# A change to a kernel

A Trainium2 kernel in raw Bass. Each change is traced through the code before it is run; then its result is given, and at the end why.

## The inputs

The reference program's inputs, by name, type and shape:

~~~text
x: float32 [8, 128, 256]
ctx_2048: float32 [8, 128, 256]
mask_BxS2_bk0: bool [8, 128]
L0_attn_W_attn: float32 [256, 768]
L0_attn_W_proj: float32 [256, 256]
L0_attn_lambda_q1: float32 [256]
L0_attn_lambda_k1: float32 [256]
L0_attn_lambda_q2: float32 [256]
L0_attn_lambda_k2: float32 [256]
L0_xattn_W_fc: float32 [256, 256]
L0_xattn_b_fc: float32 [256]
L0_xattn_W_q: float32 [256, 256]
L0_xattn_b_q: float32 [256]
L0_xattn_W_k: float32 [256, 256]
L0_xattn_b_k: float32 [256]
L0_xattn_W_v: float32 [256, 256, 1, 1]
L0_xattn_b_v: float32 [256]
L0_ffn_ln1_w: float32 [256]
L0_ffn_ln2_w: float32 [256]
L0_ffn_kv_d_w: float32 [256, 64]
L0_ffn_q_d_w: float32 [256, 64]
L0_ffn_k_u_w: float32 [64, 128]
L0_ffn_v_u_w: float32 [64, 256]
L0_ffn_q_u_w: float32 [64, 128]
L0_ffn_rope_k_w: float32 [256, 128]
L0_ffn_rope_q_w: float32 [64, 128]
L0_ffn_o_w: float32 [256, 256]
L0_ffn_sh_gate: float32 [256, 128]
L0_ffn_sh_up: float32 [256, 128]
L0_ffn_sh_down: float32 [128, 256]
L0_ffn_r_gate: float32 [7, 256, 128]
L0_ffn_r_up: float32 [7, 256, 128]
L0_ffn_r_down: float32 [7, 128, 256]
L0_ffn_router_w: float32 [256, 7]
L0_ffn_router_b: float32 [7]
L1_attn_Wq: float32 [256, 256]
L1_attn_Wk: float32 [256, 256]
L1_attn_Wv: float32 [256, 256]
L1_attn_Wo: float32 [256, 256]
L1_attn_gamma: float32 [16]
L1_attn_beta: float32 [16]
L1_ffn_router_w: float32 [64, 256]
L1_ffn_gate_up_proj: float32 [64, 128, 256]
L1_ffn_down_proj: float32 [64, 256, 64]
L1_ffn_shared_gate_w: float32 [64, 256]
L1_ffn_shared_up_w: float32 [64, 256]
L1_ffn_shared_down_w: float32 [256, 64]
L1_ffn_shared_expert_gate_w: float32 [1, 256]
~~~

## The kernel

This version passes the check below. Parts that the changes do not touch are left out, as marked.

~~~python
from contextlib import ExitStack
import numpy as np
import concourse.bass as bass
from concourse import mybir
F32 = mybir.dt.float32
BF16 = mybir.dt.bfloat16
F32R = mybir.dt.float32r
I32 = mybir.dt.int32
U8 = mybir.dt.uint8
ALU = mybir.AluOpType
ACT = mybir.ActivationFunctionType
AX_X = mybir.AxisListType.X
P = 128
NB = 8
D = 256
KC = D // P
GROUPS = 2
GB = NB // GROUPS
# ... lines 19 to 22 left out
LAT = 64
# ... lines 24 to 28 left out
C_ID, C_TRI, C_NEG, C_COS, C_SIN, C_MASK, C_SEL, C_PAR, C_PICK = 0, 128, 256, 384, 512, 640, 644, 646, 648
C_END = 650
WEIGHTS = {
    "w0_qk": KC * 512, "w0_v": KC * D, "w0_o": KC * D,
    "wx_fc": KC * D, "wx_q": KC * D, "wx_k": KC * D, "wx_v": KC * D,
    "wm_lat": KC * P, "wm_kx": KC * D, "wm_kr": KC * D, "wm_up": 3 * D, "wm_qr": D, "wm_o": KC * D,
# ... lines 35 to 39 left out
class Phase:
    total = {}
    def __init__(self, name, fires, turns=NB):
        self.name, self.fires = name, fires
        self.base = dict(Phase.total)
        for s, n in fires.items():
            Phase.total[s] = Phase.total.get(s, 0) + n * turns
def build(nc, t_in, out):
    Phase.total = {}
    common = {"xt_ps": 1, "xt_sb": 1}
    attn = dict(common, v_ps=1, va_sb=1, mv_sb=1, s_ps=2, o_ps=1, ou_sb=1, on_ps=1, rec=1, o_sb=1, z_sb=1)
    norm = dict(bst=1, bag=1, bve=1, bpw=1, x_out=1)
    soft = dict(attn, mx=2, mt_ps=1, mt_sb=1, st_ps=1, exp=2)
    proj = dict(ot_ps=1, ot_sb=1, pr_ps=1)
    ATTN0 = Phase("attn0", dict(soft, **norm, k_ps=1, q_ps=1, qk_a=1, **proj))
    XATTN0 = Phase("xattn0", dict(soft, **norm, fc_ps=1, rc_sb=1, rf_ps=1, rf_sb=1, k_ps=1, q_ps=1, rn_ps=1, qk_a=1, xbv=1, x_ref=1))
    MLA0 = Phase("mla0", dict(soft, rms_e=1, rms_p=1, xc0=1, xcur=1, lat_ps=1, lat_sb=1, rot_ps=1, qk_ps=1, rope_a=1, rope_b=1,
                              k_sb=1, q_sb=1, hsq=1, hms=1, hpw=1, hn=1, xh=1, **proj))
    ROUTE0 = Phase("route0", dict(rt_ps=1, rt_sb=1, ht_m=1, ht_h=1, ht=1, lg_ps=1, lg_sb=1))
    RULE0 = Phase("rule0", dict(lg_e=1, r1=1, r2=1, r3=8, r4=1, r5=1, r6=1, cb=1, cbt_ps=2, cbt_sb=2), turns=1)
    MOE0 = Phase("moe0", dict(bst=8, bag=8, bve=2, bpw=2, x_out=8), turns=1)
    ATTN1 = Phase("attn1", dict(attn, **norm, fm_g=1, fm_b=1, fm_s=1, fm_c=1, fm_q=1, fm_v=1, fm_e=1, fm_p=1, fm_r=1, fm_y=1, yt_ps=1,
                                qk_ps=1, qk_a=1, sub=2, exp=2, ze=1, **proj))
    XATTN1 = Phase("xattn1", dict(xt_ps=2, xt_sb=2, s_ps=1, mxr=1, mx=1, exp=1, pt_ps=1, pt_a=1, pr_ps=2, rec=1, rv=1,
                                  z_sb=4, bst=4, bag=4, bve=1, bpw=1, x_out=4), turns=GROUPS)
    ROUTE1 = Phase("route1", dict(rt_ps=2, rt_sb=2, ht_m=1, ht_h=1, ht=1, lg_ps=1, lg_sb=1), turns=GROUPS)
    RULE1 = Phase("rule1", dict(lg_e=1, r1=4, r2=1, r3=1, r4=1, r5=1, r6=1, r7=1, cb=1, cbt_ps=1, cbt_sb=1), turns=GROUPS)
    MOE1 = Phase("moe1", dict(bst=8, bag=8, bve=2, bpw=2, x_out=8), turns=1)
    ctx = ExitStack()
    with ctx:
        def sb(name, shape, dt=F32):
            return ctx.enter_context(nc.sbuf_tensor(name, shape, dt))
        def sem(name):
            return ctx.enter_context(nc.semaphore(name))
# ... lines 74 to 80 left out
        W = {n: sb(n, [P, c]) for n, c in WEIGHTS.items()}
        R = {n: sb("row_" + n, [P, c]) for n, c in ROWS.items()}
        CONST = sb("CONST", [P, C_END])
# ... lines 84 to 98 left out
        xcur = sb("xcur", [P, D])
        junk_a = sb("junk_a", [P, D])
        xT = sb("xT", [P, KC, P])
        rtT = sb("rtT", [P, KC, P])
        rT = sb("rT", [P, 2 * KC, P])
        latT = sb("latT", [P, P])
        stat = sb("stat", [P, 2, KC, P])
        raw = sb("raw", [P, KC, P])
        rope1 = sb("rope1", [P, 2 * KC, P])
        rope2 = sb("rope2", [P, 2 * KC, P])
# ... lines 109 to 157 left out
        blkh = [sb(f"blkh{k}", [P, BLK], F32R) for k in range(2)]
        blkl = [sb(f"blkl{k}", [P, BLK], F32R) for k in range(2)]
        S = ctx.enter_context(nc.psum_tensor("S", [P, 2048], F32))
        T = [ctx.enter_context(nc.psum_tensor(f"T{k}", [P, 512], F32)) for k in range(2)]
        M = ctx.enter_context(nc.psum_tensor("M", [P, 512], F32))
# ... lines 163 to 168 stand in the diff
        sems = {n: sem("s_" + n) for n in names}
        s_x0, s_x1, s_ctxt, s_ctx, s_cst, s_row = sem("s_x0"), sem("s_x1"), sem("s_ctxt"), sem("s_ctx"), sem("s_cst"), sem("s_row")
        s_w = {n: sem("s_w_" + n) for n in ("a", "b", "c", "d", "e")}
        s_wlam, s_wk, s_wq = sem("s_wlam"), sem("s_wk"), sem("s_wq")
        s_pick = sem("s_pick")
# ... lines 174 to 181 left out
        WGROUP = {"w0_v": "a", "w0_o": "a", "wx_fc": "b", "wx_q": "b", "wx_k": "b", "wx_v": "b",
                  "cols": "b", "wm_lat": "c", "wm_kx": "c", "wm_kr": "c", "wm_up": "c", "wm_qr": "c", "wm_o": "c",
                  "w_rt0": "d", "w1_qk": "e", "w1_v": "e", "w1_o": "e", "w_rt1": "e"}
        NW = {g: 16 * sum(1 for v in WGROUP.values() if v == g) for g in "abcde"}
        def wait(eng, ph, s, i, k=0, past=False):
            per = ph.fires.get(s, 0)
            if per == 0 and (k or not (isinstance(i, int) or past)):
                return
            if per == 0:
                i = 0
            v = ph.base.get(s, 0) + per * i + k
            if isinstance(v, int) and v <= 0:
                return
            eng.wait_ge(sems[s], v)
# ... lines 196 to 200 left out
        def router(old):
            if old and old[0] is MLA0:
                return (ROUTE0, old[1])
# ... lines 204 to 211 left out
        READ_BANKS = ((M[:, :], OB[:, :]), (T[1][:, :], sbank(3)))
        RT_BANKS = ((T[0][:, :], sbank(0)), (sbank(2), sbank(3)))
        LG_BANKS = (M, T[0])
        def wv(n, k=KC):
            return W[n][:, :].rearrange("p (k n) -> p k n", k=k)
# ... lines 217 to 220 left out
        t0 = T[0][:, :].rearrange("p (k t) -> p k t", t=P)
        t1 = T[1][:, :].rearrange("p (k t) -> p k t", t=P)
# ... lines 223 to 238 left out
        def _(sp):
            sp.dma_start(CONST[:, :], t_in["consts"]).then_inc(s_cst, 16)
            sp.dma_start(X[:, 0:2, :], t_in["x"].rearrange("b t d -> t b d")[:, 0:2, :]).then_inc(s_x0, 16)
            sp.dma_start(W["lams"][:, :], t_in["lams"]).then_inc(s_wlam, 16)
            for part, s_part in ((1, s_wk), (0, s_wq)):
                cut = slice(part * D, part * D + D)
                sp.dma_start(wv("w0_qk")[:, :, cut], t_in["w0_qk"].rearrange("p (k n) -> p k n", k=KC)[:, :, cut]).then_inc(s_part, 16)
            def weights(g):
                for n, gg in WGROUP.items():
                    if gg == g:
                        sp.dma_start(W[n][:, :], t_in[n]).then_inc(s_w[g], 16)
# ... lines 250 to 254 left out
            for n in ROWS:
                sp.dma_start(R[n][:, :], t_in["row_" + n].to_broadcast([P, ROWS[n]])).then_inc(s_row, 16)
# ... lines 257 to 260 left out
            sp.dma_start(MKU[:, :], t_in["mask"].to_broadcast([P, NB * P // 4])).then_inc(s_mk, 16)
            def moe(name, which):
# ... lines 263 to 267 left out
                def load_b(n, slot):
                    def spread(e, p0, np_):
                        row = dr[e:e + 1, :] if isinstance(e, int) else dr[bass.ds(e, 1), :]
                        sp.dma_start(wb[slot][p0:p0 + np_, :], row.to_broadcast([np_, NB * P])).then_inc(s_wb[slot], 16)
# ... lines 272 to 307 left out
        def blocks(eng, m, split, unit, early=False, low=None):
            u0, n_blocks = m["u0"], m["n"]
            def block(n, u, slot, k, nxt):
                if nxt and early:
                    split(*nxt)
                unit(0, u, slot, k)
                if nxt and not early:
                    split(*nxt)
                if nxt and low:
                    low(*nxt)
# ... lines 318 to 322 left out
            for n in range(2 * ((n_blocks - 2) // 2) + 1, n_blocks):
                nxt = (n + 1, (n + 1) % 2, (n + 1) // 2 + 1) if n + 1 < n_blocks else None
                block(n, u0 + 2 * n, n % 2, n // 2 + 1, nxt)
        def walk(turn, eng, start=None, rule=None, experts=None, last=None, early=None, readout=None):
            for name, chain in (("moe0", [ATTN0, XATTN0, MLA0]), ("moe1", [ATTN1])):
                seq = [(ph, i) for ph in chain for i in range(NB)]
                def batch(n):
                    return seq[n] if 0 <= n < len(seq) else None
# ... lines 331 to 337 stand in the diff
                elif start is not None:
                    start(m)
                if rule is not None:
                    rule(m["rule"])
                if experts is not None:
# ... lines 343 to 346 left out
        def _(pool):
# ... lines 348 to 358 left out
            def power(ph, i, s_in, s_out_, out_, in_, n=1):
                wait(pool, ph, s_in, i, 1)
                pool.tensor_tensor(out_, in_, neghalf[:, 0:n], ALU.pow).then_inc(sems[s_out_], 1)
            def a0(ph, i):
                if "rms_p" in ph.fires:
                    power(ph, i, "rms_e", "rms_p", rms[:, 2:3], rms[:, 1:2])
            def low(ph, i):
                wait(pool, ph, "ht_m", i, 1)
                dst = HTl[:, :, i, :] if isinstance(i, int) else HTl[:, :, bass.ds(i, 1), :]
                apart(pool, "pool")
                pool.tensor_tensor(dst, rtT[:, :, :], xm[:, :, :], ALU.subtract).then_inc(sems["ht"], 1)
            def plus_bias(ph, i):
# ... lines 371 to 373 left out
                wait(pool, ATTN0, "x_out", i, 1)
                apart(pool, "pool")
                pool.tensor_tensor(X[:, i, :], X[:, i, :], R["bv"][:, :], ALU.add).then_inc(sems["xbv"], 1)
            def d2(ph, i):
                if "bve" in ph.fires:
                    power(ph, i, "bve", "bpw", rstd[:, :], bve[:, :])
                if ph is MLA0:
                    power(ph, i, "hms", "hpw", hrm[:, 2:3], hrm[:, 1:2])
                    wait(pool, ph, "hpw", i, 1)
                    apart(pool, "pool")
                    pool.tensor_tensor(H[:, i, :], z[:, :], hrm[:, 2:3].to_broadcast([P, D]), ALU.mult).then_inc(sems["hn"], 1)
            def last(ph):
                for h in range(2):
# ... lines 387 to 399 stand in the diff
                for g in range(GROUPS):
                    power(XATTN1, g, "bve", "bpw", rstd8[:, group(g)], bve8[:, group(g)], GB)
            walk(turn, pool, last=last, readout=readout)
        @block.scalar
        def _(act):
# ... lines 405 to 409 left out
            def square(ph, i):
                wait(act, XATTN0, "x_out", i, 1)
                wait(act, ph, "rms_e", i)
                apart(act, "act")
                act.activation(junk_a[:, :], X[:, i, :], ACT.Square, accum_out=rms[:, 0:1]).then_inc(sems["xc0"], 1)
            def scaled(ph, i):
                wait(act, ph, "rms_p", i, 1)
                wait(act, ph, "xt_ps", i)
                apart(act, "act")
                act.activation(xcur[:, :], X[:, i, :], ACT.Copy, scale=rms[:, 2:3]).then_inc(sems["xcur"], 1)
            def x_t(ph, i):
                if i == 0 and ph is XATTN0:
                    act.wait_ge(s_w["b"], NW["b"])
                wait(act, ph, "xt_ps", i, 1)
                src = M[:, 0:D].rearrange("p (k t) -> p k t", k=KC)
                if ph.name in XT_SCALE:
                    for k in range(KC):
                        ins = act.activation(xT[:, k, :], src[:, k, :], ACT.Copy, scale=col(XT_SCALE[ph.name] + k))
                    ins.then_inc(sems["xt_sb"], 1)
                else:
                    act.activation(xT[:, :, :], src, ACT.Copy).then_inc(sems["xt_sb"], 1)
# ... lines 431 to 435 left out
            def k_pairs(ph, i):
                if ph is ATTN0:
                    wait(act, ph, "k_ps", i, 1)
                    wait(act, ph, "st_ps", i - 1)
                    head_pairs(i, t0[:, KC:2 * KC, :])
                if ph is MLA0:
                    wait(act, ph, "k_sb", i, 1)
                    wait(act, ph, "st_ps", i - 1)
                    head_pairs(i, raw[:, :, :])
                if ph is XATTN0:
                    wait(act, ph, "k_ps", i, 1)
# ... lines 447 to 452 left out
            def q_stat(ph, i):
                wait(act, ph, "q_ps", i, 1)
# ... lines 455 to 459 left out
                act.activation(stat[:, i % 2, :, :], t0[:, 0:KC, :], ACT.Copy, scale=qscale[:, 0:1]).then_inc(sems["qk_a"], 1)
            def context_features(ph, i):
                wait(act, ph, "fc_ps", i, 1)
                wait(act, ph, "v_ps", i)
# ... lines 464 to 472 left out
            def latent(ph, i):
                wait(act, ph, "lat_ps", i, 1)
                wait(act, ph, "v_ps", i)
                act.activation(latT[:, :], M[:, 256:256 + P], ACT.Copy).then_inc(sems["lat_sb"], 1)
            def values(ph, i):
                if i == 0:
                    act.wait_ge(s_pinit, N_INIT)
                wait(act, ph, "v_ps", i, 1)
                wait(act, ph, "o_ps", i - 1)
                act.activation(VA[:, i % 2, :, 0:HD], M[:, 256:512].rearrange("p (h d) -> p h d", h=NH), ACT.Copy).then_inc(sems["va_sb"], 1)
            def y(ph, i):
# ... lines 484 to 486 left out
                act.activation(stat[:, i % 2, :, :], t1[:, KC:2 * KC, :], ACT.Copy).then_inc(sems["qk_a"], 1)
            def weigh(ph, i, h):
# ... lines 489 to 493 left out
                else:
                    wait(act, ph, "st_ps", i, 1)
                    wait(act, ph, "o_ps", i)
                    act.activation(PT[:, hs, :], S[:, 1024 * h:1024 * h + 1024].rearrange("p (h t) -> p h t", h=8), ACT.Exp,
                                   scale=1.0 if ph is ATTN0 else 0.25).then_inc(sems["exp"], 1)
# ... lines 499 to 523 left out
            def rule(ph):
                if ph is RULE0:
                    n = E0
                    wait(act, ROUTE0, "lg_sb", NB)
# ... lines 528 to 559 left out
            def maps(now, before, after):
                if after:
                    x_t(*after)
                if now:
                    y(*now)
                if before:
                    weigh(*before, 1)
                if before and not now:
# ... lines 568 to 571 left out
                    values(*after)
                    map_square(*after)
                if before:
                    o_t(*before)
                if now:
# ... lines 577 to 602 stand in the diff
                    token_features(*after)
                if now:
                    weigh(*now, 0)
                if router(old):
                    router_xt(*router(old))
                if now:
                    weigh(*now, 1)
                if router(old):
# ... lines 611 to 616 stand in the diff
                               ACT.Copy).then_inc(sems[sb_], 1)
            def first_group():
                for h in range(2):
                    pair_tokens(XATTN1, "xt_ps", "xt_sb", X_BANKS, 0, h)
                load_table(ACT.Exp, 2)
# ... lines 622 to 657 left out
        def _(dve):
            dve.wait_ge(s_cst, 16)
            dve.tensor_copy(identb[:, :], ident).then_inc(s_init, 1)
            dve.tensor_copy(negb[:, :], CONST[:, C_NEG:C_NEG + P]).then_inc(s_init, 1)
            dve.memset(ones[:, :], 1.0).then_inc(s_lam, 1)
            dve.tensor_copy(pick[:, :, :], CONST[:, C_PICK:C_PICK + KC].unsqueeze(2).to_broadcast([P, KC, P])).then_inc(s_pick, 1)
            dve.tensor_scalar(negbT[:, :], tri, -1.0, -NEG, ALU.add, ALU.mult).then_inc(s_pick, 1)
            dve.wait_ge(s_wlam, 16)
            lr = W["lams"][:, :].rearrange("p (a k) -> p a k", a=4)
            dve.tensor_tensor(lamp[:, 0, :], lr[:, 0, :], lr[:, 1, :], ALU.mult).then_inc(s_lam, 1)
            dve.tensor_tensor(lamp[:, 1, :], lr[:, 2, :], lr[:, 3, :], ALU.mult).then_inc(s_lam, 1)
            dve.wait_ge(s_lamp, 1)
            dve.tensor_reduce(lam[:, 0:2], OB[:, 0:2 * KC].rearrange("p (a k) -> p a k", a=2), AX_X, ALU.add).then_inc(s_lam, 1)
# ... lines 671 to 674 left out
            dve.tensor_scalar(lam[:, 5:6], lam[:, 4:5], 0.2, -c8, ALU.add, ALU.mult).then_inc(s_init, 1)
            dve.wait_ge(s_init, 3)
            dve.scalar_tensor_tensor(qscale[:, :], in0=CONST[:, C_SEL + 1:C_SEL + 2], scalar=lam[:, 5:6],
                                     in1=CONST[:, C_SEL:C_SEL + 1], op0=ALU.mult, op1=ALU.add).then_inc(s_lam, 1)
            def a0(ph, i):
                if "rms_e" in ph.fires:
                    wait(dve, ph, "xc0", i, 1)
                    wait(dve, ph, "rms_p", i)
                    dve.tensor_scalar(rms[:, 1:2], rms[:, 0:1], 1.0 / D, EPS, ALU.mult, ALU.add).then_inc(sems["rms_e"], 1)
            def reference_features(ph, i):
                wait(dve, ph, "rn_ps", i, 1)
                wait(dve, ph, "st_ps", i - 1)
                dve.tensor_tensor(stat[:, i % 2, :, :], t1[:, KC:2 * KC, :],
                                  W["cols"][:, QB:QB + KC].unsqueeze(2).to_broadcast([P, KC, P]), ALU.add).then_inc(sems["qk_a"], 1)
                wait(dve, ph, "xbv", i, 1)
                dve.tensor_tensor(X[:, i, :], T[1][:, 0:D], X[:, i, :], ALU.add).then_inc(sems["x_ref"], 1)
            def rope(ph, i):
                for s, tb, cc, dst in ((1, t1, C_SIN, rope2), (0, t0, C_COS, rope1)):
                    wait(dve, ph, "qk_ps" if s == 0 else "rot_ps", i, 1)
                    dve.tensor_tensor(dst[:, :, :], tb, CONST[:, cc:cc + P].unsqueeze(1).to_broadcast([P, 2 * KC, P]),
                                      ALU.mult).then_inc(sems["rope_a" if s == 0 else "rope_b"], 1)
                wait(dve, ph, "rope_a", i, 1)
                wait(dve, ph, "rope_b", i, 1)
                wait(dve, ph, "mv_sb", i)
                wait(dve, ph, "st_ps", i - 1)
                dve.tensor_tensor(raw[:, :, :], rope1[:, KC:2 * KC, :], rope2[:, KC:2 * KC, :], ALU.add).then_inc(sems["k_sb"], 1)
                dve.tensor_tensor(stat[:, i % 2, :, :], rope1[:, 0:KC, :], rope2[:, 0:KC, :], ALU.add).then_inc(sems["q_sb"], 1)
            def bits(ph, i):
                wait(dve, ph, "rt_sb", i, 1)
                wait(dve, ph, "ht_h", i)
                wait(dve, ph, "ht", i)
                dve.tensor_scalar(xm[:, :, :].bitcast(I32), rtT[:, :, :].bitcast(I32), HIGH, None,
                                  ALU.bitwise_and).then_inc(sems["ht_m"], 1)
            def logits(ph, i):
                if i == 0:
                    dve.wait_ge(s_row, 16 * len(ROWS))
                wait(dve, ph, "lg_ps", i, 1)
                dve.tensor_tensor(lg0[:, i, :], T[1][:, 256:256 + E0], R["rb"][:, :], ALU.add).then_inc(sems["lg_sb"], 1)
            def feature_map(ph, i, part):
# ... lines 714 to 716 left out
                def g(c_):
                    return R["gb"][:, c_ * HD:c_ * HD + HD].unsqueeze(1).to_broadcast([P, 2 * NH, HD])
                def per_head(k):
                    return fms[:, k, :].unsqueeze(2).to_broadcast([P, 2 * NH, HD])
                if part == 0:
                    wait(dve, ph, "qk_ps", i, 1)
                    wait(dve, ph, "fm_q", i)
                    wait(dve, ph, "yt_ps", i)
                    dve.tensor_tensor(fm1[:, :, :], src, g(0), ALU.mult).then_inc(sems["fm_g"], 1)
                    wait(dve, ph, "fm_g", i, 1)
                    dve.tensor_tensor(fm2[:, :, :], fm1[:, :, :], g(1), ALU.add).then_inc(sems["fm_b"], 1)
                    wait(dve, ph, "fm_b", i, 1)
                    dve.tensor_reduce(fms[:, 0, :], fm2[:, :, :], AX_X, ALU.add).then_inc(sems["fm_s"], 1)
                    wait(dve, ph, "fm_s", i, 1)
                    dve.scalar_tensor_tensor(fm1[:, :, :], in0=per_head(0), scalar=-1.0 / HD, in1=fm2[:, :, :],
                                             op0=ALU.mult, op1=ALU.add).then_inc(sems["fm_c"], 1)
                if part == 1:
                    wait(dve, ph, "fm_q", i, 1)
                    dve.tensor_reduce(fms[:, 1, :], fm2[:, :, :], AX_X, ALU.add).then_inc(sems["fm_v"], 1)
                    wait(dve, ph, "fm_v", i, 1)
                    dve.tensor_scalar(fms[:, 2, :], fms[:, 1, :], 1.0 / HD, EPS, ALU.mult, ALU.add).then_inc(sems["fm_e"], 1)
                if part == 2:
# ... lines 739 to 741 left out
                    dve.tensor_tensor(fm1[:, :, :], fm1[:, :, :], per_head(0), ALU.mult).then_inc(sems["fm_y"], 1)
# ... lines 743 to 745 left out
            def rule0(ph):
                dve.wait_ge(s_pinit, N_INIT)
                wait(dve, ph, "lg_e", 0, 1)
                dve.tensor_scalar(es[:, :, 0:7], ex[:, :, 0:7], 1.0, None, ALU.add).then_inc(sems["r1"], 1)
# ... lines 750 to 756 left out
                dve.tensor_tensor(rsm[:, 0, :], m8[:, :, 0], m8[:, :, 1], ALU.add).then_inc(sems["r4"], 1)
# ... lines 758 to 764 left out
                dve.tensor_tensor(cbs0[:, :, 0:E0 - 1], sel[:, :, 0:E0 - 1],
                                  rsm[:, 1, :].unsqueeze(2).to_broadcast([P, NB, E0 - 1]), ALU.mult).then_inc(sems["cb"], 1)
            def select(ph, g):
                gs = group(g)
                wait(dve, ROUTE1, "lg_sb", g, 1)
# ... lines 770 to 777 left out
            def combine(ph, g):
# ... lines 779 to 784 left out
                dve.tensor_tensor(es[:, gs, :], ex[:, gs, 0:64], sel[:, gs, :], ALU.mult).then_inc(sems["r5"], 1)
                wait(dve, ph, "r5", g, 1)
                dve.reciprocal(cbs1[:, gs, 64], rsm[:, 2, gs])
                dve.tensor_reduce(rsm[:, 0, gs], es[:, gs, :], AX_X, ALU.add).then_inc(sems["r6"], 1)
# ... lines 789 to 791 left out
                dve.tensor_tensor(cbs1[:, gs, 0:64], es[:, gs, :], rsm[:, 1, gs].unsqueeze(2).to_broadcast([P, GB, 64]),
                                  ALU.mult).then_inc(sems["cb"], 1)
            def masked(ph, i, h):
# ... lines 795 to 797 left out
                dve.tensor_tensor(SM[:, hs, :], S[:, 1024 * h:1024 * h + 1024].rearrange("p (h t) -> p h t", h=8),
                                  tri.unsqueeze(1).to_broadcast([P, 8, P]), ALU.mult).then_inc(sems["sub"], 1)
# ... lines 800 to 808 left out
            def maxima_t(ph, i):
                wait(dve, ph, "mt_ps", i, 1)
                wait(dve, ph, "st_ps", i)
                dve.tensor_tensor(mT[:, :, :], S[:, 0:P].unsqueeze(1).to_broadcast([P, 2, P]),
                                  CONST[:, C_PAR:C_PAR + 2].unsqueeze(2).to_broadcast([P, 2, P]), ALU.mult).then_inc(sems["mt_sb"], 1)
            def divided(ph, i):
# ... lines 815 to 817 left out
                if ph is ATTN1:
                    dve.tensor_scalar(mx[:, :], den, EPS, None, ALU.add).then_inc(sems["ze"], 1)
# ... lines 820 to 824 left out
                dve.tensor_tensor(O[:, :].rearrange("p (h d) -> p h d", h=NH), ob[:, :, 0:HD],
                                  rec[:, :].unsqueeze(2).to_broadcast([P, NH, HD]), ALU.mult).then_inc(sems["o_sb"], 1)
# ... lines 827 to 829 left out
            def layernorm(ph, i):
# ... lines 831 to 836 left out
                dve.tensor_scalar(bve[:, :], bag[:, 1:2], EPS, None, ALU.add).then_inc(sems["bve"], 1)
            def x_out(ph, i):
                wait(dve, ph, "bpw", i, 1)
                dve.tensor_scalar(X[:, i, :], z[:, :], bag[:, 0:1], rstd[:, 0:1], ALU.subtract, ALU.mult).then_inc(sems["x_out"], 1)
            def d2(ph, i):
                wait(dve, ph, "x_out", i)
                if ph is XATTN0:
                    wait(dve, ph, "o_sb", i, 1)
                    dve.tensor_tensor(z[:, :], O[:, :], at(X, i), ALU.add).then_inc(sems["z_sb"], 1)
                elif ph is ATTN0:
                    wait(dve, ph, "pr_ps", i, 1)
                    dve.scalar_tensor_tensor(z[:, :], in0=OB[:, 0:D], scalar=OUT0, in1=at(X, i),
                                             op0=ALU.mult, op1=ALU.add).then_inc(sems["z_sb"], 1)
                elif ph is MLA0:
                    wait(dve, ph, "pr_ps", i, 1)
                    wait(dve, ph, "hn", i)
                    dve.tensor_tensor(z[:, :], OB[:, 0:D], at(X, i), ALU.add).then_inc(sems["z_sb"], 1)
                    wait(dve, ph, "z_sb", i, 1)
                    dve.tensor_tensor(at(X, i), z[:, :], at(X, i), ALU.add).then_inc(sems["xh"], 1)
                    dve.tensor_tensor_reduce(out=junk[:, :], in0=z[:, :], in1=z[:, :], scale=1.0, scalar=0.0,
                                             op0=ALU.mult, op1=ALU.add, accum_out=hrm[:, 0:1]).then_inc(sems["hsq"], 1)
                    wait(dve, ph, "hsq", i, 1)
                    dve.tensor_scalar(hrm[:, 1:2], hrm[:, 0:1], 1.0 / D, EPS, ALU.mult, ALU.add).then_inc(sems["hms"], 1)
                    return
                else:
                    wait(dve, ph, "pr_ps", i, 1)
                    dve.tensor_tensor(z[:, :], OB[:, 0:D], at(X, i), ALU.add).then_inc(sems["z_sb"], 1)
# ... lines 864 to 883 left out
            def experts(m, name):
                ub = [M, OB]
                def unit(half, u, slot, k):
                    later = not isinstance(u, int) or u >= 2
                    dve.wait_ge(s_gu, u + 1)
                    if name == "moe0" and not later:
                        dve.tensor_scalar(hid0[half][:, :], ub[half][:, :], m["scale"], None, ALU.mult).then_inc(s_h0, 1)
                    else:
# ... lines 892 to 894 left out
                        dve.scalar_tensor_tensor(hid0[half][:, :], in0=ub[half][:, :], scalar=m["scale"],
                                                 in1=wb[slot][:, 512 * half:512 * half + 512],
                                                 op0=ALU.mult, op1=ALU.mult).then_inc(s_h0, 1)
# ... lines 898 to 901 left out
                    dve.tensor_tensor(hid[half][:, :], hid0[half][:, :], sil[half][:, :], ALU.mult).then_inc(s_hid, 1)
# ... lines 903 to 913 left out
            def last(ph):
                m = MOES[ph.name]
                def normalise(h):
                    wait(dve, ph, "bpw", 0, h + 1)
                    for i in range(4 * h, 4 * h + 4):
                        dve.tensor_scalar(X[:, i, :], S[:, i * D:i * D + D], bag8[:, i, 0:1], rstd8[:, i:i + 1],
                                          ALU.subtract, ALU.mult).then_inc(sems["x_out"], 1)
                for h in range(2):
# ... lines 922 to 928 left out
                    dve.tensor_scalar(bve8[:, 4 * h:4 * h + 4], bag8[:, 4 * h:4 * h + 4, 1], EPS, None, ALU.add).then_inc(sems["bve"], 1)
                    if h:
                        normalise(0)
                normalise(1)
                if ph is MOE0:
                    dve.wait_ge(s_mk, 16)
                    dve.tensor_copy(MK[:, :, :].rearrange("p b t -> p (b t)"), MKU[:, :].bitcast(U8)).then_inc(s_init, 1)
# ... lines 936 to 942 stand in the diff
                    if after:
                        feature_map(*after, 0)
                    if before:
                        divided(*before)
                    if now:
                        masked(*now, 0)
                    if after:
                        feature_map(*after, 1)
                        feature_map(*after, 2)
                    if now:
                        masked(*now, 1)
# ... lines 954 to 961 stand in the diff
                if before:
# ... lines 963 to 968 stand in the diff
                    bits(*router(old))
                if before:
                    d2(*before)
                if router(old):
                    logits(*router(old))
                if after and after[0] is XATTN0:
                    reference_features(*after)
            def maximum(g):
# ... lines 977 to 980 left out
                dve.tensor_scalar(mx8[:, 1, group(g)], mx8[:, 0, group(g)], -1.0 / 16, None, ALU.mult).then_inc(sems["mx"], 1)
            def read_and_add(g):
# ... lines 983 to 985 left out
                dve.tensor_tensor(rc8[:, 2, group(g)], rc8[:, 1, group(g)], VALID[:, group(g)], ALU.mult).then_inc(sems["rv"], 1)
                wait(dve, XATTN1, "rv", g, 1)
                for b_ in range(GB):
                    wait(dve, XATTN1, "pr_ps", g, b_ // 2 + 1)
                    n, bank = GB * g + b_, READ_BANKS[g][b_ // 2]
                    dve.scalar_tensor_tensor(X[:, n, :], in0=bank[:, b_ % 2 * D:b_ % 2 * D + D], scalar=rc8[:, 2, n:n + 1],
                                             in1=X[:, n, :], op0=ALU.mult, op1=ALU.add).then_inc(sems["z_sb"], 1)
# ... lines 993 to 999 left out
                dve.tensor_scalar(bve8[:, group(g)], bag8[:, group(g), 1], EPS, None, ALU.add).then_inc(sems["bve"], 1)
            def normalised(g):
                wait(dve, XATTN1, "bpw", g, 1)
                for n in range(GB * g, GB * g + GB):
                    dve.tensor_scalar(X[:, n, :], X[:, n, :], bag8[:, n, 0:1], rstd8[:, n:n + 1],
                                      ALU.subtract, ALU.mult).then_inc(sems["x_out"], 1)
# ... lines 1006 to 1009 left out
            def group_logits(g):
                wait(dve, ROUTE1, "lg_ps", g, 1)
                dve.tensor_copy(lg1[:, group(g), :], LG_BANKS[g][:, 0:GB * E1].rearrange("p (b n) -> p b n", n=E1)).then_inc(sems["lg_sb"], 1)
# ... lines 1013 to 1037 left out
        def _(pe):
            pe.wait_ge(s_cst, 16)
            def mm(out_, lhsT, rhs, start=True, stop=True, **kw):
                return pe.matmul(out_, lhsT, rhs, start=start, stop=stop, **kw)
# ... lines 1042 to 1045 left out
            def a0(ph, i):
                if ph is ATTN0:
                    pe.wait_ge(s_x0, 16)
                    if i >= 2:
                        pe.wait_ge(s_x1, 16)
                if ph is XATTN0:
                    wait(pe, ATTN0, "x_out", i, 1)
                if ph is MLA0:
                    wait(pe, ph, "xcur", i, 1)
                if ph is ATTN1:
                    wait(pe, MOE0, "x_out", 0, i + 1)
                wait(pe, ph, "va_sb", i)
                wait(pe, ph, "xt_sb", i)
                src = xcur if ph is MLA0 else X[:, i, :]
                for k in range(KC):
                    ins = pe.transpose(M[:, k * P:k * P + P], src[:, k * P:k * P + P], ident)
                ins.then_inc(sems["xt_ps"], 1)
            def free0(ph, i):
                wait(pe, ph, "mv_sb", i)
                wait(pe, ph, "qk_a", i)
                wait(pe, ph, "rope_a", i)
            def columns(bank, c0, w, src):
                for c_ in range(KC):
                    ins = over_k(bank[:, c0 + c_, :], lambda k: w[:, k, c_ * P:c_ * P + P], src)
                return ins
            def f1(ph, i):
                if ph is ATTN0:
                    if i == 0:
                        pe.wait_ge(s_lam, 3)
                        mm(OB[:, 0:2 * KC], ones[:, :], lamp[:, :, :]).then_inc(s_lamp, 1)
                        pe.wait_ge(s_wk, 16)
                    wait(pe, ph, "xt_sb", i, 1)
                    free0(ph, i)
                    w = wv("w0_qk")
                    columns(t0, KC, w[:, :, 256:512], lambda k: xT[:, k, :]).then_inc(sems["k_ps"], 1)
                if ph is XATTN0:
# ... lines 1082 to 1084 left out
                    wait(pe, ph, "x_ref", i)
                    columns(t1, KC, wv("wx_fc"), lambda k: CTXT[:, k, i, :]).then_inc(sems["fc_ps"], 1)
                if ph is MLA0:
                    if i == 0:
                        pe.wait_ge(s_w["c"], NW["c"])
                    lt = wv("wm_lat")
                    wait(pe, ph, "xt_sb", i, 1)
                    over_k(M[:, 256:256 + P], lambda k: lt[:, k, :], lambda k: xT[:, k, :]).then_inc(sems["lat_ps"], 1)
            def f2(ph, i):
                if ph is XATTN0:
                    wait(pe, ph, "rc_sb", i, 1)
                    free0(ph, i)
                    columns(t0, KC, wv("wx_k"), lambda k: rT[:, KC + k, :]).then_inc(sems["k_ps"], 1)
# ... lines 1098 to 1120 stand in the diff
                        pe.wait_ge(s_wq, 16)
                    wait(pe, ph, "mv_sb", i, 1)
                    w = wv("w0_qk")
                    columns(t0, 0, w[:, :, 0:256], lambda k: xT[:, k, :]).then_inc(sems["q_ps"], 1)
                if ph is XATTN0:
                    wait(pe, ph, "rf_sb", i, 1)
                    columns(t1, KC, wv("wx_q"), lambda k: rT[:, k, :]).then_inc(sems["q_ps"], 1)
                    for k in range(KC):
                        ins = pe.transpose(t1[:, k, :], rT[:, k, :], ident)
                    ins.then_inc(sems["rn_ps"], 1)
            def f4(ph, i):
# ... lines 1132 to 1138 stand in the diff
                over_k(M[:, 256:512], lambda k: src[:, k, :], lambda k: v[:, k, :]).then_inc(sems["v_ps"], 1)
            def qkv(ph, i):
                if i == 0:
                    pe.wait_ge(s_w["e"], NW["e"])
                w, v = wv("w1_qk"), wv("w1_v")
                wait(pe, ph, "xt_sb", i, 1)
                wait(pe, ph, "fm_g", i)
                over_k(T[0][:, :], lambda k: xT[:, k, :], lambda k: w[:, k, :]).then_inc(sems["qk_ps"], 1)
                over_k(M[:, 256:512], lambda k: xT[:, k, :], lambda k: v[:, k, :]).then_inc(sems["v_ps"], 1)
            def y(ph, i):
# ... lines 1149 to 1151 left out
                for c_ in range(4):
                    ins = pe.transpose(T[1][:, c_ * P:c_ * P + P], y[:, c_ * P:c_ * P + P], ident)
                ins.then_inc(sems["yt_ps"], 1)
            def scores_of(ph, i):
                wait(pe, ph, "mv_sb", i, 1)
                wait(pe, ph, "q_sb" if ph is MLA0 else "qk_a", i, 1)
                wait(pe, ph, "exp", i)
                wait(pe, ph, "sub", i)
                if ph is MLA0 and i == 0:
# ... lines 1161 to 1163 left out
                if ph is MLA0:
                    for g in range(4):
                        mm(S[:, 512 * g:512 * g + 512], identb[:, :], negb[:, :].unsqueeze(1).to_broadcast([P, 4, P]), stop=False)
                for c_ in range(KC):
                    for g, rows in enumerate(QUADS):
                        ins = mm(S[:, 512 * g + 256 * c_:512 * g + 256 * c_ + 256], stat[rows, i % 2, c_, :], mv[rows, i % 2, c_, :, :],
                                 start=ph is not MLA0, stop=ph is not MLA0 or c_ == KC - 1)
# ... lines 1171 to 1217 left out
            def rule(ph):
                cbs = cbs0 if ph is RULE0 else cbs1
                wait(pe, ph, "z_sb", 0, past=True)
                for i in range(NB):
# ... lines 1222 to 1225 left out
                    bank = (OB, T[1])[i // 4]
# ... lines 1227 to 1260 left out
            def residual(ph, j):
                if ph is ROUTE0:
                    wait(pe, ph, "exp", 0)
                    wait(pe, ph, "sub", 0)
                    wait(pe, MLA0, "xh", 2 * j + 2)
# ... lines 1266 to 1270 left out
            def start(m):
# ... lines 1272 to 1277 left out
                wait(pe, prev, "lg_sb", m["routed"])
# ... lines 1279 to 1303 left out
            def router_xt(ph, i, after):
                wait(pe, MLA0, "hn", i, 1)
                if after:
                    wait(pe, MLA0, "rope_b", after[1], 1)
                else:
                    wait(pe, MLA0, "rope_b", NB)
                wait(pe, ph, "lg_sb", i)
                for k in range(KC):
                    ins = pe.transpose(t1[:, k, :], H[:, i, k * P:k * P + P], ident)
                ins.then_inc(sems["rt_ps"], 1)
            def logits(ph, i):
                if i == 0:
                    pe.wait_ge(s_w["d"], NW["d"])
                w = wv("w_rt0")
                wait(pe, ph, "rt_sb", i, 1)
                over_k(T[1][:, 256:256 + E0], lambda k: rtT[:, k, :], lambda k: w[:, k, :]).then_inc(sems["lg_ps"], 1)
            def maps(now, before, after):
                if after:
                    a0(*after)
                if now:
                    y(*now)
                if after:
                    qkv(*after)
                if before:
                    weighted(*before)
                if now:
                    scores_of(*now)
                if before:
# ... lines 1332 to 1352 stand in the diff
                    outputs(*before)
                if after:
                    f2(*after)
                if now:
                    scores_t(*now)
                if before:
                    o_t(*before)
                if rt:
                    router_xt(*rt, after)
                if after:
                    f3(*after)
                if before:
                    project(*before)
                if rt:
                    logits(*rt)
                if after:
                    f4(*after)
                if rt and not now:
                    for j in ((0, 1) if before else (2,)):
                        residual(rt[0], j)
            def tokensT(g, banks, done):
                for h in range(2):
                    wait(pe, *done, GB * g + 2 * h + 2)
                    bank = banks[g][h].rearrange("p (k b t) -> p k b t", k=KC, b=2)
                    for b_ in range(2):
                        for k in range(KC):
                            ins = pe.transpose(bank[:, k, b_, :], X[:, GB * g + 2 * h + b_, k * P:k * P + P], ident)
# ... lines 1380 to 1443 left out
    for row in range(P):
# ... lines 1445 to 1456 left out
def kernel(**inputs):
# ... lines 1458 to 1481 left out
    up = np.zeros((P, 3, D), np.float32)
# ... lines 1483 to 1535 left out
~~~

## The check

Each version is built for the chip and then run in the instruction-level simulator with its race detector on. The run must end, and the outputs must be finite and agree with the reference within bounds. A version can fail by a data race, a semaphore race, a deadlock, NaN or inf, wrong values, a read of memory that it has not written, or a refusal by the build. The simulator fills memory that was never written with NaN and refuses most reads of bytes that still belong to an earlier tile.

## Change 1, to the kernel above

~~~diff
--- before.py
+++ after.py
@@ -163,6 +163,7 @@
         OB = ctx.enter_context(nc.psum_tensor("OB", [P, 512], F32))
         N_INIT = 20
         QUADS = [slice(32 * g, 32 * g + 32) for g in range(4)]
+        LO, HI = slice(0, LAT), slice(LAT, P)
         ident = CONST[:, C_ID:C_ID + P]
         tri = CONST[:, C_TRI:C_TRI + P]
         names = sorted(Phase.total)
@@ -331,7 +332,7 @@
                 for n in range(-1, len(seq) + 2):
                     if n == len(seq) and name == "moe1" and early is not None:
                         early()
-                    turn(batch(n), batch(n - 1), batch(n + 1), batch(n - 2))
+                    turn(batch(n), batch(n - 1), batch(n + 1), batch(n - 2), batch(n + 2))
                 m = MOES[name]
                 if name == "moe1" and readout is not None:
                     readout()
@@ -387,13 +388,13 @@
                     wait(pool, ph, "bve", 0, h + 1)
                     pool.tensor_tensor(rstd8[:, 4 * h:4 * h + 4], bve8[:, 4 * h:4 * h + 4], neghalf[:, 0:4],
                                        ALU.pow).then_inc(sems["bpw"], 1)
-            def turn(now, before, after, old):
-                if after and after[0] is MLA0:
-                    a0(*after)
+            def turn(now, before, after, old, far):
                 if after and after[0] is XATTN0:
                     plus_bias(*after)
                 if router(old):
                     low(*router(old))
+                if far and far[0] is MLA0:
+                    a0(*far)
                 if before:
                     d2(*before)
             def readout():
@@ -577,26 +578,23 @@
                     weigh(*now, 0)
                 if after:
                     map_root(*after)
-            def turn(now, before, after, old):
+            def turn(now, before, after, old, far):
                 if ATTN1 in [t_[0] for t_ in (now, before, after) if t_]:
                     maps(now, before, after)
                     return
-                nxt = after[0] if after else None
-                if nxt is MLA0:
-                    square(*after)
+                nxt, ahead = after[0] if after else None, far and far[0] is MLA0
                 if now:
                     values(*now)
-                if nxt is MLA0:
-                    scaled(*after)
-                if nxt in (ATTN0, XATTN0):
+                if after:
                     x_t(*after)
                 if before:
                     outputs(*before)
                 if nxt is MLA0:
-                    x_t(*after)
                     latent(*after)
                 if nxt is XATTN0:
                     context_features(*after)
+                if ahead:
+                    square(*far)
                 if after:
                     k_pairs(*after)
                 if nxt is XATTN0:
@@ -611,6 +609,8 @@
                     high(*router(old))
                 if nxt is ATTN0:
                     q_stat(*after)
+                if ahead:
+                    scaled(*far)
             def pair_tokens(ph, ps, sb_, banks, g, h):
                 wait(act, ph, ps, g, h + 1)
                 act.activation(tokT[:, :, pair(g, h), :], banks[g][h].rearrange("p (k b t) -> p k b t", k=KC, b=2),
@@ -936,7 +936,7 @@
                     dve.wait_ge(s_init, 4)
                     dve.tensor_reduce(VALID[:, :], MK[:, :, :], AX_X, ALU.max)
                     dve.tensor_scalar(MKN[:, :, :], MK[:, :, :], -NEG, NEG, ALU.mult, ALU.add).then_inc(s_mk2, 1)
-            def turn(now, before, after, old):
+            def turn(now, before, after, old, far):
                 if old and "x_out" in old[0].fires:
                     x_out(*old)
                 if ATTN1 in [t_[0] for t_ in (now, before, after) if t_]:
@@ -954,8 +954,6 @@
                     if before:
                         d2(*before)
                     return
-                if after:
-                    a0(*after)
                 if now:
                     maxima(*now)
                     maxima_t(*now)
@@ -963,6 +961,8 @@
                     divided(*before)
                 if after and after[0] is MLA0:
                     rope(*after)
+                if far and far[0] is MLA0:
+                    a0(*far)
                 if before and before[0] is not XATTN0:
                     o_t(*before)
                 if router(old):
@@ -1098,23 +1098,30 @@
                     wait(pe, ph, "xt_sb", i, 1)
                     columns(t1, 0, wv("wx_fc"), lambda k: xT[:, k, :]).then_inc(sems["rf_ps"], 1)
                 if ph is MLA0:
-                    kx, up = wv("wm_kx"), wv("wm_up", 3)
-                    free0(ph, i)
-                    wait(pe, ph, "rope_b", i)
-                    wait(pe, XATTN0, "x_ref", NB)
-                    wait(pe, ROUTE0, "lg_sb", i - 3)
-                    columns(t1, KC, wv("wm_kr"), lambda k: xT[:, k, :])
+                    up = wv("wm_up", 3)
                     wait(pe, ph, "lat_sb", i, 1)
                     for c_ in range(KC):
-                        ins = mm(t1[:, c_, :], W["wm_qr"][:, c_ * P:c_ * P + P], latT[:, :])
+                        cs = slice(c_ * P, c_ * P + P)
+                        mm(t0[:, KC + c_, :], up[LO, 0, cs], latT[LO, :], start=False, stop=False, skip_group_check=True)
+                        ins = mm(t1[:, c_, :], W["wm_qr"][HI, cs], latT[HI, :])
                     ins.then_inc(sems["rot_ps"], 1)
+                    mm(M[:, 256:512], latT[LO, :], up[LO, 2, :]).then_inc(sems["v_ps"], 1)
                     for c_ in range(KC):
-                        cs = slice(c_ * P, c_ * P + P)
-                        for k in range(KC):
-                            mm(t0[:, KC + c_, :], kx[:, k, cs], xT[:, k, :], start=(k == 0), stop=False)
-                        mm(t0[:, KC + c_, :], up[:, 0, cs], latT[:, :], start=False)
-                        ins = mm(t0[:, c_, :], up[:, 1, cs], latT[:, :])
+                        ins = mm(t0[:, c_, :], up[HI, 1, c_ * P:c_ * P + P], latT[HI, :], start=False, stop=c_ == KC - 1, skip_group_check=True)
                     ins.then_inc(sems["qk_ps"], 1)
+            def keys(ph, i):
+                if ph is not MLA0:
+                    return
+                kx = wv("wm_kx")
+                free0(ph, i)
+                wait(pe, ph, "rope_b", i)
+                wait(pe, XATTN0, "x_ref", NB)
+                wait(pe, ROUTE0, "lg_sb", i - 3)
+                columns(t1, KC, wv("wm_kr"), lambda k: xT[:, k, :])
+                for c_ in range(KC):
+                    for k in range(KC):
+                        mm(t0[:, KC + c_, :], kx[:, k, c_ * P:c_ * P + P], xT[:, k, :], start=(c_ == 0 and k == 0), stop=False,
+                           skip_group_check=True)
             def f3(ph, i):
                 if ph is ATTN0:
                     if i == 0:
@@ -1132,7 +1139,6 @@
                 if i == 0 and ph is ATTN0:
                     pe.wait_ge(s_w["a"], NW["a"])
                 if ph is MLA0:
-                    mm(M[:, 256:512], latT[:, :], wv("wm_up", 3)[:, 2, :]).then_inc(sems["v_ps"], 1)
                     return
                 v = wv("wx_v" if ph is XATTN0 else "w0_v")
                 src = rT[:, KC:2 * KC, :] if ph is XATTN0 else xT[:, :, :]
@@ -1332,21 +1338,20 @@
                     outputs(*before)
                     o_t(*before)
                     project(*before)
-            def turn(now, before, after, old):
+            def turn(now, before, after, old, far):
                 if ATTN1 in [t_[0] for t_ in (now, before, after) if t_]:
                     maps(now, before, after)
                     return
-                rt, late = router(old), after and after[0] is MLA0
+                rt = router(old)
                 if now:
                     scores_of(*now)
-                if after and not late:
+                if after:
                     a0(*after)
                 if before:
                     weighted(*before)
-                if late:
-                    a0(*after)
                 if after:
                     f1(*after)
+                    keys(*after)
                 if now:
                     maxima_t(*now)
                 if before:
~~~

### Trace

1. Hunks in order.
 - New slices `LO`=0:64, `HI`=64:128.
 - `walk` passes a fifth argument, `batch(n + 2)`.
 - Pool: `a0` moves from `after` to `far`, behind `low`.
 - ACT: `square` and `scaled` move to `far` (rms, junk_a, xcur). `x_t` comes before `outputs` for MLA0 too.
 - DVE: `a0` moves to `far`, after `rope`.
 - PE `f2`: latent products use half the rows. The v product moves in from `f4`. New `keys` writes t0 and t1 (T[0], T[1]) with one start flag on T[0].
 - PE `turn`: `a0` always before `weighted`, `keys` directly after `f1`.

2. Is X ready for the early square? MLA0 batch j sits at seq index 16+j, so `far` meets it at n=14+j. `square` waits `XATTN0, "x_out", i, 1`. DVE issues XATTN0 j's `x_out(*old)` at n=10+j. At n=14, j=0, it comes from turn 10; at n=21, j=7, from turn 17. The printed later write to X[:, j] is MLA0's `xh`, at n=17+j. This closes.

3. Can the rms columns be overwritten early? `square` j waits `rms_e` at j, so DVE has read column 0 of j-1. DVE waits `rms_p` at j before column 1. Column 2: Pool writes it after `rms_e` j, which needs `xc0` j, issued on ACT after `scaled` j-1. ACT is strict FIFO, and `xc0` is attached to the square's completion. The chain closes.

4. Can xcur be overwritten before it is transposed? `scaled` j waits `xt_ps` at base+j, meaning batches 0..j-1. In turn n=14+j, PE runs `a0(*after)` for MLA0 j-1 early. For j=0 the count is the whole of XATTN0, whose batch 7 is `after` at n=14. For j=7, n=21, `after` is MLA0 6. PE's next transpose waits `xcur` i,1. One buffer suffices.

5. Does the far chain make a cycle? At n=18, `now`=MLA0 2, `after`=MLA0 3, `far`=MLA0 4, `old`=MLA0 0.
 - ACT issues `square(4)` before `k_pairs(3)`.
 - DVE issues `rope(3)`, then `a0(4)`, then `bits(0)`.
 - Pool `low(0)` waits `ht_m`, then does `a0(4)`.
 - ACT `scaled(4)` is last and waits `rms_p`.
 `bits(0)` needs `rt_sb` from ACT's router copy, issued before `scaled`. That needs PE `router_xt`, which waits `rope_b` of batch 3, which DVE produces before `a0(4)`. Pool's `d2` stands after `a0`; PE's `router_xt` needs `hn` 0 from turn 17. No edge returns to ACT's end. At n=14 there is no router and the chain is shorter. At n=22 `far` is None.

6. Does moving PE `a0` ahead of `weighted` block? It waits `va_sb` i, which is `values(*now)`, the first ACT item. That waits `v_ps` of `now` (previous turn) and `o_ps` i-1 counted for `now`, reached by the previous turn's `weighted`. `xt_sb` i is older. ACT then takes `x_t(after)`, needing this `a0`, before `outputs(before)`, needing `weighted`; PE issues them in that order. This closes.

7. Do the waits of `keys` look back only? For MLA0 3 at n=18: `mv_sb` 3, `rope_a` 3 and `rope_b` 3 come from batch 2 in turn 17; `ROUTE0 lg_sb` 0 adds nothing beyond its base. At n=22, `after`=MLA0 7, it needs `lg_sb` 4: route batch 3, `old` of turn 21. At n=15, `x_ref` NB comes from DVE's end of turn 14, whose `rn_ps` is in PE's turn 14 `f3`. `qk_a` resolves to its MLA0 base, all of XATTN0. Nothing waits on later work of the same PE turn.

8. Are T[0] and T[1] free at the new time? T[0] was last read by `k_pairs` (`mv_sb`) or rope (`rope_a`). T[1] was read by rope (`rope_b`), by XATTN0's `reference_features` (`qk_a`, `x_ref`), and by router logits (`lg_sb`). The router copy's read precedes `lg_ps`, since `logits` waits `rt_sb`. All are waited for before the first write.

9. Does the single start give right sums? `start=(c_ == 0 and k == 0)` clears the bits of all of T[0] over four quadrants, as the output has 128 partitions. c_=0,k=0 overwrites; k=1 adds. c_=1,k=0 has no start and finds clear bits, so it overwrites; k=1 adds. In `f2` the LO products add on columns 256..511. The q products meet clear bits on columns 0..255 and overwrite, one matmul each. The Trainium skill's PSUM page gives this idiom, disjoint columns with the first flag only, as a working one. The old form had a start per column block, which was safe only while each group ran whole; now they interleave, and the flags match.

10. Could a PE instruction between `keys` and `f2` start a group in T[0]? Between them stand `maxima_t` (read by DVE from S[:, 0:P]) and `outputs(before)`. The body of `outputs` is left out; printed consumers of the output path read OB. No printed line touches T[0].

11. Half-row operands: `up[LO, 0, cs]` with `latT[LO, :]` both start at partition 0, `up[HI, 1, …]`, `W["wm_qr"][HI, cs]` and `latT[HI, :]` at 64. Row tile positions are legal. Do different row tiles meet in one bank? The order is LO→T0, HI→T1, LO→T0, HI→T1, LO→M, HI→T0, HI→T0. The TensorE page warns that such tiles can run together, and the PSUM page that two row tiles in one bank collide. The final HI→T0 is issued behind LO→M, and that shares rows with the last LO→T0, so it streams after it. The remaining margin is drain time; matmuls end in program order. `keys` used all rows, so it conflicts with both halves. No overlap in one bank is shown.

12. Does dropping the other 64 rows change values? It is exact if the weights' other halves are zero. The host has `up = np.zeros((P, 3, D), …)`; the filling lines are left out, as is the one for wm_qr. LAT=64 and the zero base fit a 64+64 split.

13. Early v product: it writes M[:, 256:512] after `lat_sb` i,1, so ACT has read the latent columns. `xt_sb` was waited for in `f1`, and `va_sb` in `a0`. `v_ps` now fires before the q products read latT. Can `latent` i+1 overwrite latT? It also waits `lat_ps` i+1,1, from a PE matmul issued after those products, and matmuls complete in order. xT is read by `keys` after `lat_ps`, but `x_t` i+1 waits `xt_ps` of a later transpose. Both close.

14. rope: `rot_ps` comes after the t1 products and `keys`; `qk_ps` after all t0 writes. While DVE reads T[1], PE writes M and T[0]. Different banks.

15. Weighing: no printed line yields a fault. The riskiest new access is the start-free q product into t0[:, 0:KC]; the start in `keys` closes it. Residual doubt lies in the unprinted weight layout, the bank used by `outputs`, and row tiles sharing T[0]. The forecast is a pass.

Verdict before the run: it passes the check (chance of passing: 80 in 100).

### Result

The version failed with a data race.

~~~text
PsumBankConflict: PSUM bank conflict (core 0): PE WRITE(T0) and the earlier PE WRITE(T0) both use PSUM bank 4, partitions 0-31, and nothing orders them: the earlier instruction is PE instruction #1124 and engine PE is only synchronized with PE instructions through #1108. PSUM collision: two Tensor Engine matmuls from different row tiles (stationary operands at SBUF partitions 0 and 64, tiling mode 64x128) write the same PSUM bank quadrant (partitions 0-127 and 0-127) without ordering. The PE array runs different row tiles of one tiling mode concurrently; on trn2 this is NRT error 1004 (PSUM_COLLISION) at 4 or more fp32 columns per matmul and silently wrong sums at 1-2 columns.
Prior Instruction I-4856 :  PE Matmult out=[dt.float32@T0_set+384:[[512, 128], [1, 128]]] in=[dt.float32@latT_set:[[128, 64], [1, 128]], dt.float32@wm_up_set+128:[[768, 64], [1, 128]]] start_tensor_calc=False stop_tensor_calc=False tile_size=(64, 128) tile_position=(0, 0) 
Current Instruction I-4859 :  PE Matmult out=[dt.float32@T0_set:[[512, 128], [1, 128]]] in=[dt.float32@latT_set+8192:[[128, 64], [1, 128]], dt.float32@wm_up_set+49408:[[768, 64], [1, 128]]] start_tensor_calc=False stop_tensor_calc=False tile_size=(64, 128) tile_position=(64, 0) 
~~~

## Trying a fix

Step 11 met this pair and wrongly cleared it. I-4856 writes `T0_set+384`, weights at `wm_up_set+128`: the LO product of `t0[:, KC + c_, :]` for c_=1. I-4859 writes `T0_set` with weights at +49408 = 64*768+256: the HI product of `t0[:, c_, :]` for c_=0. Their row tiles (0, 0) and (64, 0) may run together in one bank. The LO product into M between them is no wait, and queue order does not separate row tiles. The change's cut to half rows set this off; `keys` uses full rows. PE must wait for completion of the last LO write to T0. `rot_ps` sits on the HI product into T1 issued right behind it, and matmuls complete in order, so waiting for it before the q products suffices. T1 gets only HI and M only LO half-row products here.

~~~diff
--- before.py
+++ after.py
@@ -1107,4 +1107,5 @@
                     ins.then_inc(sems["rot_ps"], 1)
                     mm(M[:, 256:512], latT[LO, :], up[LO, 2, :]).then_inc(sems["v_ps"], 1)
+                    wait(pe, ph, "rot_ps", i, 1)
                     for c_ in range(KC):
                         ins = mm(t0[:, c_, :], up[HI, 1, c_ * P:c_ * P + P], latT[HI, :], start=False, stop=c_ == KC - 1, skip_group_check=True)
~~~

The wait counts the `rot_ps` increment of the same batch, already issued, so it cannot deadlock. It covers both LO writes to T0 before either HI write starts. The next `rot_ps` increment comes from PE behind this wait, so the count stays exact. Bank flags and sums are unchanged. What remains is a fault hidden by this early stop: left-out weight rows, the bank of `outputs`, or a later reader of the moved `far` chain. Chance of passing: 87 in 100.

The patched version passed the check.

The run confirms that ordering the LO writes to T[0] ahead of the q products clears the message, and that no second fault shows in this check; the patched version was not run on a chip. It cures the fault. It gives up any overlap of the q products with the work up to the second HI product into T[1], which is slightly later than the last LO write.

## Why change 1 failed

The deciding rule is in the message and in the Trainium skill's PSUM page: two row tiles of one tiling mode may not write one bank × quadrant at the same time, and software must order them. Disjoint columns do not help. Before the change, full-row operands made no row tiles in these lines.

A chip is exposed too: the PSUM page measured error 1004 at 4 or more columns, and these write 128. Whether this pair's streams or drains really overlap in time is not run.

The trace in hindsight. Step 11 listed the right order and raised the right question, then closed it with "that shares rows with the last LO→T0, so it streams after it. The remaining margin is drain time; matmuls end in program order." That takes a timing estimate for an ordering. Rows shared between the product into M and the last LO product do not order the HI product, which uses other rows, after that LO product's writes. Completion in program order does not stop two writes from overlapping; the TensorE page shows tiles starting about 4 ns apart and still ending in order. It does let a wait on the semaphore of a later matmul cover an earlier one, which is what the patched version uses.

Step 15 then named the start-free q product as the riskiest new access. That is the write that collided, but the step weighed only its flags, said that the start in `keys` "closes it", and left row tiles as residual doubt. Step 9's flag reasoning stands, but disjoint columns answer only the written-bits question.

To carry over. When a change makes matmuls use only part of the contraction rows, list for each PSUM bank and quadrant the row tiles that write it. Where different row tiles of one tiling mode write the same bank × quadrant, require that a wait or an explicit drain orders the later write after the earlier one has completed; one wait may cover several writes. Program order, in-order completion and disjoint columns do not supply it.
